# A change to a kernel

A Trainium2 kernel in raw Bass. Each change is traced through the code before it is run; then its result is given, and at the end why.

## The kernel

This version passes the check below. Parts that the changes do not touch are left out, as marked.

~~~python
import concourse.bass as bass
from concourse import mybir
from contextlib import ExitStack
F32 = mybir.dt.float32
BF16 = mybir.dt.bfloat16
ALU = mybir.AluOpType
ACT = mybir.ActivationFunctionType
AX_X = mybir.AxisListType.X
EPS = 1e-5
ROUND = 1.5 * 2.0 ** 23
QMAX = 127.0
def started(value):
    return not isinstance(value, int) or value > 0
# ... lines 14 to 17 left out
def attention_block(nc, x, ctx, g_xattn, wq, wk, wv, wo, gq, gk, x1):
    B, SQ, DM = x.shape
    _, SK, DC = ctx.shape
    D = gq.shape[0]
    INNER = wq.shape[1]
    H = INNER // D
    P = 128
    PAIRS = B // 2
    QT = 2 * SQ
    G = 4
    NG = H // G
    UNITS = 2 * NG
    CM = DM // P
    CC = DC // P
    KVT = -(-SK // P)
    KV = [min(P, SK - t * P) for t in range(KVT)]
    SKP = SK + SK % 2
    NT = DM // P
    ctx_rows = ctx.rearrange("b s d -> (b s) d")
    x_rows = x.rearrange("b s d -> (b s) d")
    def shared_uses(prefetch):
# ... lines 39 to 53 stand in the diff
                  + [("q", NG, h) for h in range(G)] + [("qss", NG)])
    AT_FIRST = {k: n for n, k in enumerate(first_uses)}
# ... lines 56 to 59 left out
    def use(i, key):
        if isinstance(i, int) and i < 0:
            return AT_FIRST[key], AT_FIRST[key] % 2
# ... lines 63 to 68 stand in the diff
        def sem(name):
            return stack.enter_context(nc.semaphore(name))
        wk_hi, wk_lo = sb("wk_hi", [P, CC, INNER], BF16), sb("wk_lo", [P, CC, INNER], BF16)
        wq_hi, wq_lo = sb("wq_hi", [P, CM, INNER], BF16), sb("wq_lo", [P, CM, INNER], BF16)
        wv_hi, wv_lo = sb("wv_hi", [P, CC, INNER], BF16), sb("wv_lo", [P, CC, INNER], BF16)
# ... lines 74 to 76 left out
        khat = work[:, 0:2 * KVT * G * D].rearrange("p (u t n) -> p u t n", u=2, t=KVT)
        ksq = work[:, 2 * KVT * G * D:2 * KVT * G * D + 2 * G * D].rearrange("p (s n) -> p s n", s=2)
        assert 2 * KVT * G * D + 2 * G * D <= 2 * INNER
        ctx_raw = sb("ctx_raw", [P, 2, KVT, DC], F32)
        nat_hi, nat_lo = sb("nat_hi", [P, 2, KVT, DC], BF16), sb("nat_lo", [P, 2, KVT, DC], BF16)
        ctxT_hi, ctxT_lo = sb("ctxT_hi", [P, 2, CC, SKP], BF16), sb("ctxT_lo", [P, 2, CC, SKP], BF16)
        xin = sb("xin", [SQ, 2, DM], F32)
        xT_hi, xT_lo = sb("xT_hi", [P, CM, QT], BF16), sb("xT_lo", [P, CM, QT], BF16)
# ... lines 85 to 91 stand in the diff
        yT = sb("yT", [P, NT, QT], F32)
        xres = sb("xres", [SQ, 2, DM], F32)
        ident, ones = sb("ident", [P, P], F32), sb("ones", [P, 2], F32)
        minus_half = sb("minus_half", [P, 8], F32)
        g_row = sb("g_row", [P, 3], F32)
        gqk, gate = sb("gqk", [P, 1], F32), sb("gate", [P, 1], F32)
# ... lines 98 to 104 stand in the diff
            return stack.enter_context(nc.psum_tensor(name, [P, 512], F32))
        keys_ps = [bank(f"keys_ps{n}") for n in range(2)]
        turn_ps = [bank(f"turn_ps{n}") for n in range(2)]
        score_ps = [bank(f"score_ps{n}") for n in range(2)]
# ... lines 109 to 112 left out
        consts_ready, ident_zero, small_in = sem("consts_ready"), sem("ident_zero"), sem("small_in")
# ... lines 114 to 123 left out
        turned, turn_hi, turn_lo = sem("turned"), sem("turn_hi"), sem("turn_lo")
        scored, nmax_done, nbias_done = sem("scored"), sem("nmax_done"), sem("nbias_done")
        exp_done, rden_done, prob_done = sem("exp_done"), sem("rden_done"), sem("prob_done")
        shared_done, shared_free = sem("shared_done"), sem("shared_free")
        ctxT_hi_done, xT_hi_done, u_hi_done = sem("ctxT_hi_done"), sem("xT_hi_done"), sem("u_hi_done")
        q_hi_done, q_sq_done, o_hi_done = sem("q_hi_done"), sem("q_sq_done"), sem("o_hi_done")
        qvar_done, qrs_done = sem("qvar_done"), sem("qrs_done")
# ... lines 131 to 142 left out
        def _(sp):
# ... lines 144 to 156 left out
            def store(i, b):
                sp.wait_ge(shared_free, use(i, ("yt", b))[0] + 1)
# ... lines 159 to 168 left out
            with sp.Fori(0, PAIRS - 1) as i:
                for b in range(2):
                    sp.wait_ge(ctxT_hi_done, (i * 2 + b + 1) * CC)
# ... lines 172 to 180 left out
            for b in range(2):
                store(PAIRS - 1, b)
            for b in range(2):
                sp.wait_ge(x1_out[b], PAIRS * 16)
        @block.tensor
        def _(eng):
            pe = nc.tensor
# ... lines 188 to 194 stand in the diff
                out = keys_ps[(KVT * u + t) % 2][0:KV[t], :]
                for c in range(CC):
                    cols = slice(t * P, t * P + KV[t])
                    last = product(pe, out, ctxT_hi[:, b, c, cols], ctxT_lo[:, b, c, cols],
                                   wk_hi[:, c, hg * 512:(hg + 1) * 512], wk_lo[:, c, hg * 512:(hg + 1) * 512],
# ... lines 200 to 206 stand in the diff
                    eng.wait_ge(turn_lo, n - 1)
                for t in range(KVT):
                    last = pe.transpose(turn_ps[h % 2][:, t * P:t * P + KV[t]],
# ... lines 210 to 217 stand in the diff
                product(pe, score_ps[h % 2][0:SQ, 0:SK], qT_hi[:, h, qs], qT_lo[:, h, qs],
# ... lines 219 to 234 stand in the diff
                for t in range(KVT):
                    cols, rows = slice(c * P, (c + 1) * P), slice(0, KV[t])
                    last = product(pe, shared_ps[k][:, 0:G * SQ], nat_hi[rows, b, t, cols], nat_lo[rows, b, t, cols],
                                   pT_hi[rows, t, :], pT_lo[rows, t, :], t == 0, t == KVT - 1)
                last.then_inc(shared_done, 1)
            def turn_ctx(i, b):
                for c in range(CC):
                    n, k = use(i, ("ctx", b, c))
                    if c == 0:
                        eng.wait_ge(ctx_in[b], (i + 2) * 32)
                    if started(n - 1):
                        eng.wait_ge(shared_free, n - 1)
                    for t in range(KVT):
                        last = pe.transpose(shared_ps[k][:, t * P:t * P + KV[t]],
                                            ctx_raw[0:KV[t], b, t, c * P:(c + 1) * P], ident[0:KV[t], 0:KV[t]])
                    last.then_inc(shared_done, 1)
            def turn_x(i, b):
                n, k = use(i, ("x", b))
                eng.wait_ge(xhat_ready, (i + 1) * 2 + b + 1)
                if started(n - 1):
                    eng.wait_ge(shared_free, n - 1)
                for c in range(CM):
                    last = pe.transpose(shared_ps[k][:, c * SQ:(c + 1) * SQ],
                                        xin[:, b, c * P:(c + 1) * P], ident[0:SQ, 0:SQ])
                last.then_inc(shared_done, 1)
            def queries(i, hg):
                w = hg % NG
                for h in range(G):
                    n, k = use(i, ("q", hg, h))
                    if hg == NG and h == 0:
                        eng.wait_ge(shared_free, use(i, ("x", 1))[0] + 1)
                    if started(n - 1):
                        eng.wait_ge(shared_free, n - 1)
                    cols = slice((w * G + h) * D, (w * G + h + 1) * D)
                    for c in range(CM):
# ... lines 270 to 279 stand in the diff
                                         qsq[:, h, b * SQ:(b + 1) * SQ], ones[:, 0:1], start=True, stop=True)
                last.then_inc(shared_done, 1)
            def heads_out(i, hg):
                for h in range(G):
                    n, k = use(i, ("o", hg, h))
                    if h == 0:
                        eng.wait_ge(shared_free, use(i, ("u", 2 * hg + 1, CC - 1))[0] + 1)
                    if started(n - 1):
                        eng.wait_ge(shared_free, n - 1)
                    cols = slice((hg * G + h) * D, (hg * G + h + 1) * D)
                    for c in range(CC):
                        last = product(pe, shared_ps[k][:, 0:QT], wv_hi[:, c, cols], wv_lo[:, c, cols],
                                       uT_hi[:, c, h, :], uT_lo[:, c, h, :], c == 0, c == CC - 1)
                    last.then_inc(shared_done, 1)
            def project(i):
                for m in range(NT):
                    n, k = use(i, ("y", m))
                    if started(n - 1):
                        eng.wait_ge(shared_free, n - 1)
                    for h in range(H):
                        if m == 0 and h == H - 1:
                            eng.wait_ge(shared_free, use(i, ("o", NG - 1, G - 1))[0] + 1)
                        last = product(pe, shared_ps[k][:, 0:QT], wo_hi[:, h, m * P:(m + 1) * P],
                                       wo_lo[:, h, m * P:(m + 1) * P], oT_hi[:, h, :], oT_lo[:, h, :],
                                       h == 0, h == H - 1)
                    last.then_inc(shared_done, 1)
                for b in range(2):
                    n, k = use(i, ("yt", b))
                    eng.wait_ge(shared_free, use(i, ("y", NT - 1))[0] + 1)
                    if started(n - 1):
                        eng.wait_ge(shared_free, n - 1)
                    for m in range(NT):
                        last = pe.transpose(shared_ps[k][0:SQ, m * P:(m + 1) * P],
                                            yT[:, m, b * SQ:(b + 1) * SQ], ident[:, :])
# ... lines 314 to 354 stand in the diff
        @block.scalar
        def _(eng):
            act = nc.scalar
            def copy(out, in_):
                return act.activation(out, in_, ACT.Copy)
            def square_keys(i, u, t):
                n = i * (UNITS * KVT) + (KVT * u + t)
                k = (KVT * u + t) % 2
# ... lines 363 to 384 stand in the diff
                eng.wait_ge(shared_done, n + 1)
                copy(uT_hi[:, c, :, (u % 2) * SQ:(u % 2 + 1) * SQ],
                     shared_ps[k][:, 0:G * SQ].rearrange("p (h q) -> p h q", h=G)).then_inc(u_hi_done, 1)
            def turn_ctx_hi(i, b):
                for c in range(CC):
                    n, k = use(i, ("ctx", b, c))
                    eng.wait_ge(shared_done, n + 1)
                    copy(ctxT_hi[:, b, c, 0:SK], shared_ps[k][:, 0:SK]).then_inc(ctxT_hi_done, 1)
# ... lines 393 to 397 left out
            def queries_hi(i, hg):
                for h in range(G):
                    n, k = use(i, ("q", hg, h))
                    eng.wait_ge(shared_done, n + 1)
                    act.activation(qsq[:, h, :], shared_ps[k][:, 0:QT], ACT.Square).then_inc(q_sq_done, 1)
                    act.activation(qT_hi[:, h, :], shared_ps[k][:, 0:QT], ACT.Copy,
                                   scale=gqk[:, 0:1]).then_inc(q_hi_done, 1)
            def heads_out_hi(i, hg):
                for h in range(G):
                    n, k = use(i, ("o", hg, h))
                    eng.wait_ge(shared_done, n + 1)
# ... lines 409 to 441 stand in the diff
            for n, (src, hi, lo) in enumerate(pieces):
# ... lines 443 to 454 stand in the diff
        @block.vector
        def _(eng):
# ... lines 457 to 459 left out
            def sum_keys(i, u, t):
                n = i * (UNITS * KVT) + (KVT * u + t)
                k = (KVT * u + t) % 2
                eng.wait_ge(ksq_done, n + 1)
                dve.tensor_reduce(kss[0:KV[t], k, :], ksq[0:KV[t], k, :].rearrange("p (h d) -> p h d", h=G),
                                  AX_X, ALU.add).then_inc(kss_done, 1)
            def scale_keys(i, u, t):
                n = i * (UNITS * KVT) + (KVT * u + t)
                k = (KVT * u + t) % 2
                eng.wait_ge(krs_done, n + 1)
                rs = krs[0:KV[t], k, :].unsqueeze(2).broadcast_to([KV[t], G, D])
                dve.tensor_tensor(khat[0:KV[t], u % 2, t, :].rearrange("p (h d) -> p h d", h=G),
# ... lines 472 to 497 stand in the diff
                eng.wait_ge(u_hi_done, i * (UNITS * CC) + (u * CC + c + 1))
                cols = slice((u % 2) * SQ, (u % 2 + 1) * SQ)
                low(uT_lo[:, c, :, cols], shared_ps[k][:, 0:G * SQ].rearrange("p (h q) -> p h q", h=G),
                    uT_hi[:, c, :, cols]).then_inc(shared_free, 1)
            def turn_ctx_lo(i, b):
                for c in range(CC):
                    n, k = use(i, ("ctx", b, c))
                    eng.wait_ge(ctxT_hi_done, ((i + 1) * 2 + b) * CC + c + 1)
                    low(ctxT_lo[:, b, c, 0:SK], shared_ps[k][:, 0:SK],
                        ctxT_hi[:, b, c, 0:SK]).then_inc(shared_free, 1)
            def turn_x_lo(i, b):
# ... lines 509 to 511 left out
                low(xT_lo[:, :, cols], shared_ps[k][:, 0:CM * SQ].rearrange("p (c q) -> p c q", c=CM),
                    xT_hi[:, :, cols]).then_inc(shared_free, 1)
            def x_stats(i, b):
                eng.wait_ge(x_in[b], (i + 2) * 16)
                dve.bn_stats(ln_st[:, b, :], xin[:, b, :]).then_inc(ln_st_done, 1)
                eng.wait_ge(ln_st_done, (i + 1) * 2 + b + 1)
                eng.sem_inc(dve_passed, 1)
                dve.bn_aggr(ln_mv[:, b, :], ln_st[:, b, :]).then_inc(ln_mv_done, 1)
            def queries_lo(i, hg):
                for h in range(G):
                    n, k = use(i, ("q", hg, h))
                    eng.wait_ge(q_hi_done, (i * NG + hg) * G + h + 1)
# ... lines 524 to 529 stand in the diff
                                  ALU.add).then_inc(shared_free, 1)
            def heads_out_lo(i, hg):
                for h in range(G):
                    n, k = use(i, ("o", hg, h))
                    eng.wait_ge(o_hi_done, i * H + hg * G + h + 1)
                    low(oT_lo[:, hg * G + h, :], shared_ps[k][:, 0:QT],
                        oT_hi[:, hg * G + h, :]).then_inc(shared_free, 1)
            def residual(i):
                for m in range(NT):
                    n, k = use(i, ("y", m))
                    eng.wait_ge(shared_done, n + 1)
                    dve.tensor_copy(yT[:, m, :], shared_ps[k][:, 0:QT]).then_inc(shared_free, 1)
                for b in range(2):
# ... lines 543 to 545 left out
                    dve.scalar_tensor_tensor(out=xres[:, b, :], in0=shared_ps[k][0:SQ, :], scalar=gate[0:SQ, 0:1],
                                             in1=xres[:, b, :], op0=ALU.mult,
# ... lines 548 to 590 stand in the diff
            dve.tensor_tensor(gqk[:, :], g_row[:, 0:1], g_row[:, 1:2], ALU.mult).then_inc(gqk_ready, 1)
            turn_ctx_lo(-1, 0), turn_ctx_lo(-1, 1), turn_x_lo(-1, 0), turn_x_lo(-1, 1)
            for n, (src, hi, lo) in enumerate(pieces):
                eng.wait_ge(w_hi_done, n + 1)
# ... lines 595 to 607 stand in the diff
        @block.gpsimd
        def _(eng):
            pool = nc.gpsimd
            def key_scale(i, u, t):
                n = i * (UNITS * KVT) + (KVT * u + t)
                k = (KVT * u + t) % 2
                eng.wait_ge(kss_done, n + 1)
                eng.sem_inc(pool_passed, 1)
                pool.tensor_scalar(kvar[0:KV[t], k, :], kss[0:KV[t], k, :], 1.0 / D, EPS,
                                   ALU.mult, ALU.add).then_inc(kvar_done, 1)
                eng.wait_ge(kvar_done, n + 1)
                pool.tensor_tensor(krs[0:KV[t], k, :], kvar[0:KV[t], k, :], minus_half[0:KV[t], 0:G],
                                   ALU.pow).then_inc(krs_done, 1)
# ... lines 621 to 627 stand in the diff
                eng.sem_inc(pool_passed, 1)
                pool.tensor_scalar(ln_var[:, b:b + 1], ln_mv[:, b, 1:2], EPS, None,
                                   ALU.add).then_inc(ln_var_done, 1)
                eng.wait_ge(ln_var_done, n)
                pool.tensor_tensor(ln_rstd[:, b:b + 1], ln_var[:, b:b + 1], minus_half[0:SQ, 0:1],
                                   ALU.pow).then_inc(ln_rstd_done, 1)
                eng.wait_ge(ln_rstd_done, n)
                eng.sem_inc(pool_passed, 1)
                pool.tensor_scalar(xin[:, b, :], xin[:, b, :], ln_mv[:, b, 0:1], ln_rstd[:, b:b + 1],
                                   ALU.subtract, ALU.mult).then_inc(xhat_ready, 1)
            def split_ctx(i, b):
                eng.wait_ge(ctx_in[b], (i + 2) * 32)
                eng.sem_inc(pool_passed, 1)
                if not (isinstance(i, int) and i < 0):
                    eng.wait_ge(shared_done, use(i, ("u", UNITS - 2 + b, CC - 1))[0] + 1)
                    eng.sem_inc(pool_passed, 1)
                for part, (rows, tiles) in enumerate(((P, slice(0, KVT - 1)), (KV[-1], slice(KVT - 1, KVT)))):
# ... lines 645 to 647 left out
                    last = pool.tensor_tensor(nat_lo[0:rows, b, tiles, :], raw, nat_hi[0:rows, b, tiles, :],
                                              ALU.subtract)
# ... lines 650 to 678 stand in the diff
def ffn_block(nc, x1, g_ffn, w_gate, w_up, w_down, out):
    TOK, DM = x1.shape
    F = w_gate.shape[0]
    P = 128
    TILES = TOK // P
    CM, FT = DM // P, F // P
    CH = 512
# ... lines 686 to 691 left out
    with ExitStack() as stack:
        def sb(name, shape, dt):
            return stack.enter_context(nc.sbuf_tensor(name, shape, dt))
# ... lines 695 to 700 left out
        ident, ones = sb("ident2", [P, P], F32), sb("ones2", [P, P], F32)
        minus_half = sb("minus_half2", [P, 1], F32)
# ... lines 703 to 722 left out
        small_in, gate_ready, consts_ready, ident_zero = (
# ... lines 724 to 767 left out
        def _(eng):
            pool = nc.gpsimd
            pool.memset(ident[:, :], 0.0).then_inc(ident_zero, 1)
            pool.memset(ones[:, :], 1.0).then_inc(consts_ready, 1)
            pool.memset(minus_half[:, :], -0.5).then_inc(consts_ready, 1)
            eng.wait_ge(ident_zero, 1)
            pool.affine_select(out=ident[:, :], in_=ident[:, :], compare_op=ALU.not_equal, fill=1.0, base=0,
                               pattern=[[-1, P]], channel_multiplier=1).then_inc(consts_ready, 1)
            eng.wait_ge(consts_ready, 3)
            def layernorm(t, s):
                eng.wait_ge(mv_done, t + 1)
                eng.sem_inc(pool_passed, 1)
                pool.tensor_scalar(var[:, :], mv[:, 1:2], EPS, None, ALU.add).then_inc(var_done, 1)
                eng.wait_ge(var_done, t + 1)
                pool.tensor_tensor(rstd[:, :], var[:, :], minus_half[:, :], ALU.pow).then_inc(rstd_done, 1)
                eng.wait_ge(rstd_done, t + 1)
                eng.sem_inc(pool_passed, 1)
                pool.tensor_scalar(xin[:, s, :], xin[:, s, :], mv[:, 0:1], rstd[:, 0:1],
                                   ALU.subtract, ALU.mult).then_inc(xhat_done, 1)
# ... lines 787 to 792 left out
        def _(eng):
# ... lines 794 to 798 left out
            for w in range(3):
                eng.wait_ge(tern, w + 1)
                for a in range(CM if w < 2 else FT):
                    for o in range(0, FT if w < 2 else CM, OB):
                        if started(n - 1):
                            eng.wait_ge(w_ready, n - 1)
                        for k in range(OB):
                            last = pe.transpose(turn_ps[n % 2][:, k * P:(k + 1) * P],
# ... lines 807 to 809 left out
            def turn_x(t, s):
# ... lines 811 to 813 left out
                for c in range(CM):
                    last = pe.transpose(x_ps[:, c * P:(c + 1) * P], xq[:, c * P:(c + 1) * P], ident[:, :])
                last.then_inc(xq_turned, 1)
            def gate_up(t, s):
                eng.wait_ge(xqT_done, t + 1)
                for f in range(FC):
                    for w, ps, free, done in ((gT, gate_ps, sil_done, gate_done), (uT, up_ps, hid_done, up_done)):
                        if started(t * FC + (f - 1)):
                            eng.wait_ge(free, t * FC + (f - 1))
                        for c in range(CM):
                            last = pe.matmul(ps[f % 2][:, :], xqT[:, s, c, :], w[:, c, f * CH:(f + 1) * CH],
# ... lines 825 to 907 left out
            def x_stats(t, s):
                eng.wait_ge(xin_in[s], (t - s) * 8 + 16)
                dve.bn_stats(st[:, :], xin[:, s, :]).then_inc(st_done, 1)
                eng.wait_ge(st_done, t + 1)
                eng.sem_inc(dve_passed, 1)
                dve.bn_aggr(mv[:, :], st[:, :]).then_inc(mv_done, 1)
# ... lines 914 to 986 left out
def build(nc, x, ctx, g_xattn, g_ffn, wq, wk, wv, wo, gq, gk, w_gate, w_up, w_down, out):
    B, SQ, DM = x.shape
# ... lines 989 to 1007 left out
~~~

## The check

Each version is built for the chip and then run in the instruction-level simulator with its race detector on. The run must end, and the outputs must be finite and agree with the reference within bounds. A version can fail by a data race, a semaphore race, a deadlock, NaN or inf, wrong values, a read of memory that it has not written, or a refusal by the build. The simulator fills memory that was never written with NaN and refuses most reads of bytes that still belong to an earlier tile.

## Change 1, to the kernel above

~~~diff
--- before.py
+++ after.py
@@ -39,15 +39,14 @@
         order = []
         for u in range(UNITS):
             order += [("u", u, c) for c in range(CC)]
+            if u % 2 == 0 and (u // 2 + 1 < NG or prefetch):
+                order += [("q", u // 2 + 1, h) for h in range(G)] + [("qss", u // 2 + 1)]
+            if u % 2 == 1:
+                order += [("o", u // 2, h) for h in range(G)]
+            if prefetch and u == UNITS - 4:
+                order += [("ctx", 0, c) for c in range(CC)]
             if prefetch and u == UNITS - 3:
-                order += [("ctx", 0, c) for c in range(CC)]
-            if prefetch and u == UNITS - 2:
                 order += [("ctx", 1, c) for c in range(CC)] + [("x", 0), ("x", 1)]
-            if u % 2 == 1:
-                hg = u // 2 + 1
-                if hg < NG or prefetch:
-                    order += [("q", hg, h) for h in range(G)] + [("qss", hg)]
-                order += [("o", hg - 1, h) for h in range(G)]
         order += [("y", n) for n in range(NT)] + [("yt", b) for b in range(2)]
         return order
     first_uses = ([("ctx", b, c) for b in range(2) for c in range(CC)] + [("x", 0), ("x", 1)]
@@ -63,6 +62,11 @@
         last = isinstance(i, int) and i == PAIRS - 1
         k = (AT_LAST if last else AT_LOOP)[key] + len(first_uses)
         return i * USES + k, k % 2
+    def prob_turn(i, u, h):
+        return i * (2 * G * UNITS) + (2 * G * (u + 1) + h)
+    def key_turn(i, u, h):
+        first = isinstance(i, int) and i < 0 and u == UNITS
+        return i * (2 * G * UNITS) + (2 * G * u - G + h) + (G if first else 0)
     with ExitStack() as stack:
         def sb(name, shape, dt):
             return stack.enter_context(nc.sbuf_tensor(name, shape, dt))
@@ -85,7 +89,7 @@
         qT_hi, qT_lo = sb("qT_hi", [P, G, QT], BF16), sb("qT_lo", [P, G, QT], BF16)
         qsq = sb("qsq", [P, G, QT], F32)
         kT_hi, kT_lo = sb("kT_hi", [P, G, SKP], BF16), sb("kT_lo", [P, G, SKP], BF16)
-        prob = sb("prob", [SQ, G, KVT * P], F32)
+        prob = sb("prob", [SQ, 2, G, KVT * P], F32)
         pT_hi, pT_lo = sb("pT_hi", [P, KVT, G * SQ], BF16), sb("pT_lo", [P, KVT, G * SQ], BF16)
         uT_hi, uT_lo = sb("uT_hi", [P, CC, G, QT], BF16), sb("uT_lo", [P, CC, G, QT], BF16)
         oT_hi, oT_lo = sb("oT_hi", [P, H, QT], BF16), sb("oT_lo", [P, H, QT], BF16)
@@ -98,7 +102,7 @@
         ln_st, ln_mv = sb("ln_st", [SQ, 2, 6], F32), sb("ln_mv", [SQ, 2, 2], F32)
         ln_var, ln_rstd = sb("ln_var", [SQ, 2], F32), sb("ln_rstd", [SQ, 2], F32)
         kss, kvar, krs = (sb(n, [P, 2, G], F32) for n in ("kss", "kvar", "krs"))
-        qvar, qrs = sb("qvar", [SQ, 2 * G], F32), sb("qrs", [SQ, 2 * G], F32)
+        qvar, qrs = sb("qvar", [SQ, 2 * G], F32), sb("qrs", [SQ, 2, 2 * G], F32)
         nmax, nbias = sb("nmax", [SQ, UNITS * G], F32), sb("nbias", [SQ, UNITS * G], F32)
         den, rden = sb("den", [SQ, UNITS * G], F32), sb("rden", [SQ, UNITS * G], F32)
         def bank(name):
@@ -188,7 +192,7 @@
             def keys(i, u, t):
                 v = u % UNITS
                 hg, b, n = v // 2, v % 2, i * (UNITS * KVT) + (KVT * u + t)
-                if u >= UNITS and t == 0:
+                if UNITS <= u < UNITS + 2 and t == 0:
                     eng.wait_ge(shared_free, use(i, ("ctx", b, CC - 1))[0] + 1)
                 if started(n - 1):
                     eng.wait_ge(khat_done, n - 1)
@@ -200,7 +204,7 @@
                                    c == 0, c == CC - 1)
                 last.then_inc(keys_done, 1)
             def turn_keys(i, u, h):
-                n = i * (2 * G * UNITS) + (2 * G * u + h)
+                n = key_turn(i, u, h)
                 if h == 0:
                     eng.wait_ge(khat_done, i * (UNITS * KVT) + KVT * (u + 1))
                 if started(n - 1):
@@ -210,8 +214,8 @@
                                         khat[0:KV[t], u % 2, t, h * D:(h + 1) * D], ident[0:KV[t], 0:KV[t]])
                 last.then_inc(turned, 1)
             def scores(i, u, h):
-                hg, b = u // 2, u % 2
-                eng.wait_ge(turn_lo, i * (2 * G * UNITS) + (2 * G * u + h + 1))
+                b = u % 2
+                eng.wait_ge(turn_lo, key_turn(i, u, h) + 1)
                 if h >= 2:
                     eng.wait_ge(exp_done, i * (UNITS * G) + (G * u + h - 1))
                 qs = slice(b * SQ, (b + 1) * SQ)
@@ -219,16 +223,16 @@
                         kT_hi[:, h, 0:SK], kT_lo[:, h, 0:SK], True, True).then_inc(scored, 1)
             def turn_probs(i, u, h):
                 eng.wait_ge(prob_done, i * (UNITS * G) + (G * u + h + 1))
-                eng.wait_ge(turn_lo, i * (2 * G * UNITS) + (2 * G * u + G + h - 1))
+                eng.wait_ge(turn_lo, prob_turn(i, u, h) - 1)
                 for t in range(KVT):
                     last = pe.transpose(turn_ps[h % 2][:, t * SQ:(t + 1) * SQ],
-                                        prob[:, h, t * P:(t + 1) * P], ident[0:SQ, 0:SQ])
+                                        prob[:, u % 2, h, t * P:(t + 1) * P], ident[0:SQ, 0:SQ])
                 last.then_inc(turned, 1)
             def mixed(i, u, c):
                 b = u % 2
                 if c == 0:
                     eng.wait_ge(nat_ready, i * 2 + b + 1)
-                    eng.wait_ge(turn_lo, i * (2 * G * UNITS) + (2 * G * u + 2 * G))
+                    eng.wait_ge(turn_lo, prob_turn(i, u, G - 1) + 1)
                 n, k = use(i, ("u", u, c))
                 if started(n - 1):
                     eng.wait_ge(shared_free, n - 1)
@@ -270,10 +274,10 @@
                         last = product(pe, shared_ps[k][:, 0:QT], wq_hi[:, c, cols], wq_lo[:, c, cols],
                                        xT_hi[:, c, :], xT_lo[:, c, :], c == 0, c == CM - 1)
                     last.then_inc(shared_done, 1)
+            def query_squares(i, hg):
                 n, k = use(i, ("qss", hg))
                 eng.wait_ge(q_sq_done, (i * NG + hg + 1) * G)
-                if started(n - 1):
-                    eng.wait_ge(shared_free, n - 1)
+                eng.wait_ge(shared_free, n - 1)
                 for b in range(2):
                     for h in range(G):
                         last = pe.matmul(shared_ps[k][0:SQ, b * G + h:b * G + h + 1],
@@ -314,41 +318,52 @@
                     last.then_inc(shared_done, 1)
             def pair(i, last_pair):
                 for u in range(UNITS):
-                    ahead2, ahead1 = u + 2 < UNITS or not last_pair, u + 1 < UNITS or not last_pair
-                    scores(i, u, 0), scores(i, u, 1)
-                    if ahead2:
-                        keys(i, u + 2, 0)
-                    scores(i, u, 2), scores(i, u, 3)
-                    if ahead2:
-                        keys(i, u + 2, 1)
+                    ahead1, ahead2, ahead3 = (u + k < UNITS or not last_pair for k in (1, 2, 3))
+                    more_queries = u % 2 == 0 and (u // 2 + 1 < NG or not last_pair)
                     turn_probs(i, u, 0), turn_probs(i, u, 1)
-                    if ahead2:
-                        keys(i, u + 2, 2)
+                    if ahead3:
+                        keys(i, u + 3, 0)
                     turn_probs(i, u, 2), turn_probs(i, u, 3)
                     if ahead1:
-                        turn_keys(i, u + 1, 0), turn_keys(i, u + 1, 1)
+                        scores(i, u + 1, 0), scores(i, u + 1, 1)
+                    if ahead3:
+                        keys(i, u + 3, 1)
                     mixed(i, u, 0)
+                    if ahead2:
+                        turn_keys(i, u + 2, 0), turn_keys(i, u + 2, 1)
                     if ahead1:
-                        turn_keys(i, u + 1, 2), turn_keys(i, u + 1, 3)
+                        scores(i, u + 1, 2), scores(i, u + 1, 3)
                     mixed(i, u, 1)
+                    if more_queries:
+                        queries(i, u // 2 + 1)
+                    if ahead2:
+                        turn_keys(i, u + 2, 2), turn_keys(i, u + 2, 3)
+                    if ahead3:
+                        keys(i, u + 3, 2)
+                    if more_queries:
+                        query_squares(i, u // 2 + 1)
+                    if u % 2 == 1:
+                        heads_out(i, u // 2)
+                    if not last_pair and u == UNITS - 4:
+                        turn_ctx(i, 0)
                     if not last_pair and u == UNITS - 3:
-                        turn_ctx(i, 0)
-                    if not last_pair and u == UNITS - 2:
                         turn_ctx(i, 1), turn_x(i, 0), turn_x(i, 1)
-                    if u % 2 == 1:
-                        if u // 2 + 1 < NG or not last_pair:
-                            queries(i, u // 2 + 1)
-                        heads_out(i, u // 2)
                 project(i)
             eng.wait_ge(consts_ready, 4)
             turn_ctx(-1, 0), turn_ctx(-1, 1), turn_x(-1, 0), turn_x(-1, 1)
             eng.wait_ge(w_lo_done, len(pieces))
-            for u in range(UNITS, UNITS + 2):
+            for u in range(UNITS, UNITS + 3):
                 for t in range(KVT):
                     keys(-1, u, t)
-            queries(-1, NG)
+                if u == UNITS:
+                    queries(-1, NG), query_squares(-1, NG)
+                if u == UNITS + 1:
+                    for h in range(G):
+                        turn_keys(-1, UNITS, h)
             for h in range(G):
-                turn_keys(-1, UNITS, h)
+                scores(-1, UNITS, h)
+            for h in range(G):
+                turn_keys(-1, UNITS + 1, h)
             with eng.Fori(0, PAIRS - 1) as i:
                 pair(i, False)
             pair(PAIRS - 1, True)
@@ -363,22 +378,23 @@
                 eng.wait_ge(keys_done, n + 1)
                 act.activation(ksq[0:KV[t], k, :], keys_ps[k][0:KV[t], :], ACT.Square).then_inc(ksq_done, 1)
             def turn_keys_hi(i, u, h):
-                eng.wait_ge(turned, i * (2 * G * UNITS) + (2 * G * u + h + 1))
+                eng.wait_ge(turned, key_turn(i, u, h) + 1)
                 copy(kT_hi[:, h, 0:SK], turn_ps[h % 2][:, 0:SK]).then_inc(turn_hi, 1)
             def turn_probs_hi(i, u, h):
-                eng.wait_ge(turned, i * (2 * G * UNITS) + (2 * G * u + G + h + 1))
+                eng.wait_ge(turned, prob_turn(i, u, h) + 1)
                 copy(pT_hi[:, :, h * SQ:(h + 1) * SQ],
                      turn_ps[h % 2][:, 0:KVT * SQ].rearrange("p (t q) -> p t q", t=KVT)).then_inc(turn_hi, 1)
             def softmax_exp(i, u, h):
-                col, r = G * u + h, (u % 2) * G + h
-                eng.wait_ge(nbias_done, i * (UNITS * G) + (col + 1))
-                act.activation(prob[:, h, 0:SK], score_ps[h % 2][0:SQ, 0:SK], ACT.Exp,
-                               bias=nbias[:, col:col + 1], scale=qrs[:, r:r + 1],
+                v = u % UNITS
+                col, r = G * v + h, (v % 2) * G + h
+                eng.wait_ge(nbias_done, i * (UNITS * G) + (G * u + h + 1))
+                act.activation(prob[:, v % 2, h, 0:SK], score_ps[h % 2][0:SQ, 0:SK], ACT.Exp,
+                               bias=nbias[:, col:col + 1], scale=qrs[:, v // 2 % 2, r:r + 1],
                                accum_out=den[:, col:col + 1]).then_inc(exp_done, 1)
             def normalise(i, u, h):
-                col = G * u + h
-                eng.wait_ge(rden_done, i * (UNITS * G) + (col + 1))
-                act.activation(prob[:, h, 0:SK], prob[:, h, 0:SK], ACT.Copy,
+                col = G * (u % UNITS) + h
+                eng.wait_ge(rden_done, i * (UNITS * G) + (G * u + h + 1))
+                act.activation(prob[:, u % 2, h, 0:SK], prob[:, u % 2, h, 0:SK], ACT.Copy,
                                scale=rden[:, col:col + 1]).then_inc(prob_done, 1)
             def mixed_hi(i, u, c):
                 n, k = use(i, ("u", u, c))
@@ -409,33 +425,38 @@
                     copy(oT_hi[:, hg * G + h, :], shared_ps[k][:, 0:QT]).then_inc(o_hi_done, 1)
             def pair(i, last_pair):
                 for u in range(UNITS):
-                    ahead2, ahead1 = u + 2 < UNITS or not last_pair, u + 1 < UNITS or not last_pair
-                    softmax_exp(i, u, 0), softmax_exp(i, u, 1)
-                    if ahead2:
-                        square_keys(i, u + 2, 0)
-                    normalise(i, u, 0), normalise(i, u, 1)
-                    softmax_exp(i, u, 2), softmax_exp(i, u, 3)
-                    if ahead2:
-                        square_keys(i, u + 2, 1)
-                    normalise(i, u, 2), normalise(i, u, 3)
+                    ahead1, ahead2, ahead3 = (u + k < UNITS or not last_pair for k in (1, 2, 3))
+                    more_queries = u % 2 == 0 and (u // 2 + 1 < NG or not last_pair)
                     turn_probs_hi(i, u, 0), turn_probs_hi(i, u, 1)
-                    if ahead2:
-                        square_keys(i, u + 2, 2)
+                    if ahead3:
+                        square_keys(i, u + 3, 0)
                     turn_probs_hi(i, u, 2), turn_probs_hi(i, u, 3)
                     if ahead1:
-                        turn_keys_hi(i, u + 1, 0), turn_keys_hi(i, u + 1, 1)
+                        softmax_exp(i, u + 1, 0), softmax_exp(i, u + 1, 1)
+                    if ahead3:
+                        square_keys(i, u + 3, 1)
+                    if ahead1:
+                        normalise(i, u + 1, 0), normalise(i, u + 1, 1)
                     mixed_hi(i, u, 0)
+                    if ahead2:
+                        turn_keys_hi(i, u + 2, 0), turn_keys_hi(i, u + 2, 1)
                     if ahead1:
-                        turn_keys_hi(i, u + 1, 2), turn_keys_hi(i, u + 1, 3)
+                        softmax_exp(i, u + 1, 2), softmax_exp(i, u + 1, 3)
                     mixed_hi(i, u, 1)
+                    if ahead1:
+                        normalise(i, u + 1, 2), normalise(i, u + 1, 3)
+                    if more_queries:
+                        queries_hi(i, u // 2 + 1)
+                    if ahead2:
+                        turn_keys_hi(i, u + 2, 2), turn_keys_hi(i, u + 2, 3)
+                    if ahead3:
+                        square_keys(i, u + 3, 2)
+                    if u % 2 == 1:
+                        heads_out_hi(i, u // 2)
+                    if not last_pair and u == UNITS - 4:
+                        turn_ctx_hi(i, 0)
                     if not last_pair and u == UNITS - 3:
-                        turn_ctx_hi(i, 0)
-                    if not last_pair and u == UNITS - 2:
                         turn_ctx_hi(i, 1), turn_x_hi(i, 0), turn_x_hi(i, 1)
-                    if u % 2 == 1:
-                        if u // 2 + 1 < NG or not last_pair:
-                            queries_hi(i, u // 2 + 1)
-                        heads_out_hi(i, u // 2)
             eng.wait_ge(small_in, 48)
             act.activation(gate[:, :], g_row[:, 2:3], ACT.Tanh).then_inc(gate_ready, 1)
             turn_ctx_hi(-1, 0), turn_ctx_hi(-1, 1), turn_x_hi(-1, 0), turn_x_hi(-1, 1)
@@ -443,12 +464,19 @@
                 eng.wait_ge(w_in[n % 2], 16 * (n // 2 + 1))
                 copy(hi, staged(n, hi)).then_inc(w_hi_done, 1)
             eng.wait_ge(gqk_ready, 1)
-            for u in range(UNITS, UNITS + 2):
+            for u in range(UNITS, UNITS + 3):
                 for t in range(KVT):
                     square_keys(-1, u, t)
-            queries_hi(-1, NG)
+                if u == UNITS:
+                    queries_hi(-1, NG)
+                if u == UNITS + 1:
+                    for h in range(G):
+                        turn_keys_hi(-1, UNITS, h)
             for h in range(G):
-                turn_keys_hi(-1, UNITS, h)
+                softmax_exp(-1, UNITS, h)
+                normalise(-1, UNITS, h)
+            for h in range(G):
+                turn_keys_hi(-1, UNITS + 1, h)
             with eng.Fori(0, PAIRS - 1) as i:
                 pair(i, False)
             pair(PAIRS - 1, True)
@@ -472,26 +500,27 @@
                                   keys_ps[k][0:KV[t], :].rearrange("p (h d) -> p h d", h=G),
                                   rs, ALU.mult).then_inc(khat_done, 1)
             def turn_keys_lo(i, u, h):
-                eng.wait_ge(turn_hi, i * (2 * G * UNITS) + (2 * G * u + h + 1))
+                eng.wait_ge(turn_hi, key_turn(i, u, h) + 1)
                 low(kT_lo[:, h, 0:SK], turn_ps[h % 2][:, 0:SK], kT_hi[:, h, 0:SK]).then_inc(turn_lo, 1)
             def turn_probs_lo(i, u, h):
-                eng.wait_ge(turn_hi, i * (2 * G * UNITS) + (2 * G * u + G + h + 1))
+                eng.wait_ge(turn_hi, prob_turn(i, u, h) + 1)
                 cols = slice(h * SQ, (h + 1) * SQ)
                 low(pT_lo[:, :, cols], turn_ps[h % 2][:, 0:KVT * SQ].rearrange("p (t q) -> p t q", t=KVT),
                     pT_hi[:, :, cols]).then_inc(turn_lo, 1)
             def row_max(i, u, h):
-                col, r = G * u + h, (u % 2) * G + h
+                v = u % UNITS
+                col, r, n = G * v + h, (v % 2) * G + h, i * (UNITS * G) + (G * u + h + 1)
                 if h == 0:
                     eng.wait_ge(qrs_done, i * NG + u // 2 + 1)
-                eng.wait_ge(scored, i * (UNITS * G) + (col + 1))
+                eng.wait_ge(scored, n)
                 dve.tensor_reduce(nmax[:, col:col + 1], score_ps[h % 2][0:SQ, 0:SK], AX_X, ALU.max,
                                   negate=True).then_inc(nmax_done, 1)
-                eng.wait_ge(nmax_done, i * (UNITS * G) + (col + 1))
-                dve.tensor_tensor(nbias[:, col:col + 1], nmax[:, col:col + 1], qrs[:, r:r + 1],
+                eng.wait_ge(nmax_done, n)
+                dve.tensor_tensor(nbias[:, col:col + 1], nmax[:, col:col + 1], qrs[:, v // 2 % 2, r:r + 1],
                                   ALU.mult).then_inc(nbias_done, 1)
             def row_sum(i, u, h):
-                col = G * u + h
-                eng.wait_ge(exp_done, i * (UNITS * G) + (col + 1))
+                col = G * (u % UNITS) + h
+                eng.wait_ge(exp_done, i * (UNITS * G) + (G * u + h + 1))
                 dve.reciprocal(rden[:, col:col + 1], den[:, col:col + 1]).then_inc(rden_done, 1)
             def mixed_lo(i, u, c):
                 n, k = use(i, ("u", u, c))
@@ -524,6 +553,7 @@
                     dve.scalar_tensor_tensor(out=qT_lo[:, h, :], in0=shared_ps[k][:, 0:QT], scalar=gqk[:, 0:1],
                                              in1=qT_hi[:, h, :], op0=ALU.mult,
                                              op1=ALU.subtract).then_inc(shared_free, 1)
+            def query_squares_out(i, hg):
                 n, k = use(i, ("qss", hg))
                 eng.wait_ge(shared_done, n + 1)
                 dve.tensor_scalar(qvar[:, :], shared_ps[k][0:SQ, 0:2 * G], D * EPS, None,
@@ -548,43 +578,48 @@
                                              op1=ALU.add).then_inc(shared_free, 1)
             def pair(i, last_pair):
                 for u in range(UNITS):
-                    ahead2, ahead1 = u + 2 < UNITS or not last_pair, u + 1 < UNITS or not last_pair
-                    row_max(i, u, 0), row_max(i, u, 1)
-                    row_sum(i, u, 0), row_sum(i, u, 1)
+                    ahead1, ahead2, ahead3 = (u + k < UNITS or not last_pair for k in (1, 2, 3))
+                    more_queries = u % 2 == 0 and (u // 2 + 1 < NG or not last_pair)
+                    turn_probs_lo(i, u, 0), turn_probs_lo(i, u, 1)
+                    if ahead3:
+                        sum_keys(i, u + 3, 0)
+                    turn_probs_lo(i, u, 2), turn_probs_lo(i, u, 3)
+                    if ahead1:
+                        row_max(i, u + 1, 0), row_max(i, u + 1, 1)
+                    if ahead3:
+                        scale_keys(i, u + 3, 0)
+                    if ahead1:
+                        row_sum(i, u + 1, 0), row_sum(i, u + 1, 1)
+                    if ahead3:
+                        sum_keys(i, u + 3, 1)
+                    mixed_lo(i, u, 0)
                     if ahead2:
-                        sum_keys(i, u + 2, 0)
-                    row_max(i, u, 2), row_max(i, u, 3)
+                        turn_keys_lo(i, u + 2, 0), turn_keys_lo(i, u + 2, 1)
+                    if ahead3:
+                        scale_keys(i, u + 3, 1)
+                    if ahead1:
+                        row_max(i, u + 1, 2), row_max(i, u + 1, 3)
+                    mixed_lo(i, u, 1)
+                    if ahead1:
+                        row_sum(i, u + 1, 2), row_sum(i, u + 1, 3)
+                    if more_queries:
+                        queries_lo(i, u // 2 + 1)
                     if ahead2:
-                        scale_keys(i, u + 2, 0)
-                    row_sum(i, u, 2), row_sum(i, u, 3)
-                    if ahead2:
-                        sum_keys(i, u + 2, 1)
-                    turn_probs_lo(i, u, 0)
-                    if ahead2:
-                        scale_keys(i, u + 2, 1)
-                    turn_probs_lo(i, u, 1)
-                    if ahead2:
-                        sum_keys(i, u + 2, 2)
-                    turn_probs_lo(i, u, 2)
-                    if ahead2:
-                        scale_keys(i, u + 2, 2)
-                    turn_probs_lo(i, u, 3)
-                    if ahead1:
-                        turn_keys_lo(i, u + 1, 0), turn_keys_lo(i, u + 1, 1)
-                    mixed_lo(i, u, 0)
-                    if ahead1:
-                        turn_keys_lo(i, u + 1, 2), turn_keys_lo(i, u + 1, 3)
-                    mixed_lo(i, u, 1)
-                    if not last_pair and u in (3, 4):
-                        x_stats(i, u - 3)
+                        turn_keys_lo(i, u + 2, 2), turn_keys_lo(i, u + 2, 3)
+                    if ahead3:
+                        sum_keys(i, u + 3, 2)
+                    if more_queries:
+                        query_squares_out(i, u // 2 + 1)
+                    if u % 2 == 1:
+                        heads_out_lo(i, u // 2)
+                    if ahead3:
+                        scale_keys(i, u + 3, 2)
+                    if not last_pair and u in (2, 3):
+                        x_stats(i, u - 2)
+                    if not last_pair and u == UNITS - 4:
+                        turn_ctx_lo(i, 0)
                     if not last_pair and u == UNITS - 3:
-                        turn_ctx_lo(i, 0)
-                    if not last_pair and u == UNITS - 2:
                         turn_ctx_lo(i, 1), turn_x_lo(i, 0), turn_x_lo(i, 1)
-                    if u % 2 == 1:
-                        if u // 2 + 1 < NG or not last_pair:
-                            queries_lo(i, u // 2 + 1)
-                        heads_out_lo(i, u // 2)
                 residual(i)
             x_stats(-1, 0), x_stats(-1, 1)
             eng.wait_ge(small_in, 48)
@@ -595,13 +630,20 @@
                 low(lo, staged(n, hi), hi).then_inc(w_lo_done, 1)
             eng.wait_ge(gqk_ready, 1)
             eng.wait_ge(gate_ready, 1)
-            for u in range(UNITS, UNITS + 2):
+            for u in range(UNITS, UNITS + 3):
                 for t in range(KVT):
                     sum_keys(-1, u, t)
                     scale_keys(-1, u, t)
-            queries_lo(-1, NG)
+                if u == UNITS:
+                    queries_lo(-1, NG), query_squares_out(-1, NG)
+                if u == UNITS + 1:
+                    for h in range(G):
+                        turn_keys_lo(-1, UNITS, h)
             for h in range(G):
-                turn_keys_lo(-1, UNITS, h)
+                row_max(-1, UNITS, h)
+                row_sum(-1, UNITS, h)
+            for h in range(G):
+                turn_keys_lo(-1, UNITS + 1, h)
             with eng.Fori(0, PAIRS - 1) as i:
                 pair(i, False)
             pair(PAIRS - 1, True)
@@ -621,7 +663,7 @@
             def query_scale(i, hg):
                 n, k = use(i, ("qss", hg))
                 eng.wait_ge(shared_free, n + 1)
-                pool.tensor_tensor(qrs[:, :], qvar[:, :], minus_half[0:SQ, :], ALU.pow).then_inc(qrs_done, 1)
+                pool.tensor_tensor(qrs[:, hg % 2, :], qvar[:, :], minus_half[0:SQ, :], ALU.pow).then_inc(qrs_done, 1)
             def layernorm(i, b):
                 n = (i + 1) * 2 + b + 1
                 eng.wait_ge(ln_mv_done, n)
@@ -650,29 +692,31 @@
                 last.then_inc(nat_ready, 1)
             def pair(i, last_pair):
                 for u in range(UNITS):
-                    ahead2 = u + 2 < UNITS or not last_pair
-                    if ahead2:
-                        key_scale(i, u + 2, 0), key_scale(i, u + 2, 1), key_scale(i, u + 2, 2)
-                    if not last_pair and u in (3, 4):
-                        layernorm(i, u - 3)
-                    if u % 2 == 1 and (u // 2 + 1 < NG or not last_pair):
+                    ahead1, ahead2, ahead3 = (u + k < UNITS or not last_pair for k in (1, 2, 3))
+                    more_queries = u % 2 == 0 and (u // 2 + 1 < NG or not last_pair)
+                    if ahead3:
+                        key_scale(i, u + 3, 0), key_scale(i, u + 3, 1), key_scale(i, u + 3, 2)
+                    if more_queries:
                         query_scale(i, u // 2 + 1)
+                    if not last_pair and u in (2, 3):
+                        layernorm(i, u - 2)
                     if not last_pair and u >= UNITS - 2:
                         split_ctx(i, u - (UNITS - 2))
             pool.memset(ident[:, :], 0.0).then_inc(ident_zero, 1)
             pool.memset(ones[:, :], 1.0).then_inc(consts_ready, 1)
             pool.memset(minus_half[:, :], -0.5).then_inc(consts_ready, 1)
-            pool.memset(prob[:, :, SK:KVT * P], 0.0).then_inc(consts_ready, 1)
+            pool.memset(prob[:, :, :, SK:KVT * P], 0.0).then_inc(consts_ready, 1)
             eng.wait_ge(ident_zero, 1)
             pool.affine_select(out=ident[:, :], in_=ident[:, :], compare_op=ALU.not_equal, fill=1.0, base=0,
                                pattern=[[-1, P]], channel_multiplier=1).then_inc(consts_ready, 1)
             eng.wait_ge(consts_ready, 4)
             layernorm(-1, 0), layernorm(-1, 1)
             split_ctx(-1, 0), split_ctx(-1, 1)
-            for u in range(UNITS, UNITS + 2):
+            for u in range(UNITS, UNITS + 3):
                 for t in range(KVT):
                     key_scale(-1, u, t)
-            query_scale(-1, NG)
+                if u == UNITS:
+                    query_scale(-1, NG)
             with eng.Fori(0, PAIRS - 1) as i:
                 pair(i, False)
             pair(PAIRS - 1, True)
~~~

### Trace

1. The diff, in order:
- `shared_uses`: the `q`/`qss` keys move to even units, `o` stays on odd units, `ctx` 0 moves to UNITS-4, and `ctx` 1 and `x` to UNITS-3.
- New `prob_turn` and `key_turn` index the stream counted by `turned`, `turn_hi` and `turn_lo` (banks `turn_ps`).
- `prob` gains a slot by unit parity, `qrs` a slot by head group.
- Tensor: the `keys` wait is narrowed, turn indices change, `query_squares` is split out, and `pair` and the prologue are reordered. Scores run one unit ahead, key turns two, keys three.
- Scalar, vector: the same reorder; statistics columns become `u % UNITS`.
- GpSimd: `qrs[:, hg % 2, :]`, `key_scale` at u+3, `query_scale` on even units, `layernorm` at u 2 and 3, a wider memset of `prob`.

2. Shared order. Is the issue order equal to `shared_uses`? On an even u: two `mixed`, then `queries`, then `query_squares`; the list has u, q, qss. On an odd u: `mixed`, then `heads_out`; the list has u, o. `turn_ctx(i, 0)` comes at the end of u = UNITS-4, and `turn_ctx(i, 1)`, `turn_x` at the end of UNITS-3 after `heads_out`, as listed. The three engines keep this order, with key work that uses other banks in between. The prologue runs q then qss, as in `first_uses`. The numbering matches.

3. Turn numbers, prologue and first trips (G = 4, so 2*G = 8; U stands for UNITS). `key_turn(-1, U, h)` = -8U + 8U - 4 + h + 4 = h, giving 0..3. `key_turn(-1, U+1, h)` = -8U + 8U + 8 - 4 + h, giving 4..7. In pair 0, u = 0: `prob_turn` = 8 + h, giving 8..11; `turn_keys(0, 2, h)` = 16 - 4 + h, giving 12..15. For u = 1 the probabilities take 16..19 and keys of unit 3 take 20..23. Every trip adds eight and the issue order agrees.

4. Turn numbers across the loop edge. At the end of a non-last pair, u = U-1 issues `turn_keys(i, U+1, h)` = 8Ui + 8U + 4 + h. The next pair begins with `prob_turn(i+1, 0, h)` = 8U(i+1) + 8 + h, which is the next number. The middle is contiguous.

5. Turn numbers in the last pair. Write base = 8U(PAIRS-1). Does skipping key turns leave a hole? `ahead2` is `u + 2 < UNITS or not last_pair`. At u = U-3 it holds, and keys of unit U-1 take base + 8U - 12 + h + 0, in full: 8(U-1) - 4 + h = 8U - 12 + h. At u = U-2 the probabilities take base + 8(U-1) + h = base + 8U - 8 .. base + 8U - 5. `ahead2` is then False (U < U fails), so the four turns base + 8U - 4 .. base + 8U - 1 are never issued by any engine. The completed count after unit U-2 is base + 8U - 4.

6. Check of that count by addition: the prologue gives 8, earlier pairs give 8U each (base in total), units 0 to U-3 of the last pair give 8(U-2), and unit U-2 gives 4. The sum is base + 8 + 8U - 16 + 4 = base + 8U - 4, agreeing with step 5.

7. What unit U-1 then waits for. Tensor runs `turn_probs(i, U-1, 0)`: after the `prob_done` wait comes `eng.wait_ge(turn_lo, prob_turn(i, u, h) - 1)`, and `prob_turn(PAIRS-1, U-1, 0)` = base + 8U. The wait asks for base + 8U - 1, while `turn_lo` can reach only base + 8U - 4. Does another engine raise it meanwhile? `turn_lo` rises in `turn_keys_lo` and `turn_probs_lo`. Vector's next such call is `turn_probs_lo(i, U-1, 0)`, waiting `turn_hi` >= base + 8U + 1; Scalar's is `turn_probs_hi`, waiting `turned` >= base + 8U + 1; and `turned` needs the stuck transpose. All three stop. With hundreds of counts the exact U does not matter: the shortfall is three for any U of 2 or more. `prob_turn` has no branch for the last pair; only `key_turn` has one, for the prologue. The old numbering put probabilities right after the same unit's keys, so its only skipped turns were after the final probabilities.

8. Could an earlier race come first? `prob`: `softmax_exp(u+1)` writes slot (u+1) % 2, while `turn_probs(u)` reads the other. Reuse of a slot follows `turn_probs_hi` of the earlier unit on the same Scalar queue, which waited `turned`. The zero tail is memset over both slots before `consts_ready` reaches 4, which Tensor waits for. Closed.

9. `score_ps`: `scores(i, u+1, 0)` and head 1 carry no `exp_done` wait. They follow `turn_probs(u, 3)`, whose `prob_done` wait covers unit u's exponentials of heads 2 and 3. The prologue is the first use. Closed.

10. `kT`: head h of unit u+2 is turned after `scores(u+1, h)` on Tensor, and its copy waits for `turned`; the Trainium skill says matmuls complete in program order, so the old keys have been read. `khat` slot (u+3) % 2 was read by `turn_keys(u+1)` in unit u-1, and Vector passed `turn_keys_lo(u+1, 3)` before `scale_keys(u+3, 0)`. Both close.

11. `qrs` and `qvar`: group hg+1 goes to the other `qrs` slot while unit u+1 still uses hg. The overwrite of `qvar` follows `row_max`'s `qrs_done` wait for the preceding group, so the GpSimd read is finished. `qT` for the next group is written after `scores(u+1, 3)`. `keys(U+2, 0)` needs no fresh `ctx` wait, since `keys(U, 0)` on the same queue already waited for that side's transposes.

12. Waiting order in a middle unit: `keys(u+3, 1)` asks `khat_done` only for tiles two back; Vector's `scale_keys` follows GpSimd's `key_scale`, which needs only `sum_keys` placed earlier on Vector. `scores` heads 2 and 3 wait for exponentials of heads 0 and 1, already ahead on Scalar. No cycle appears before the last pair. SP's loads are in lines left out, so their exact timing is not judged.

13. Forecast: the buffers moved by the change are ordered through the loop, and the kernel advances to the last unit of the last pair. There `turn_lo` is three counts short on every schedule, with nothing left that could raise it, so a hang is certain and ranks above any possible fault elsewhere.

Verdict before the run: it deadlocks (chance of passing: 3 in 100).

### Result

The version deadlocked.

~~~text
DeadlockException: Deadlock detected!
simulate(): machine quiescent with 33 timeline(s) still parked — deadlock:
  core 0 I-187: parked on SemWait { wait: SyncWait { sync_type: semaphore, id: 142, ant_name: Some("shared_free"), wait_mode: sem_ge_imm, wait_value: Some(1023), wait_reg: None }, receive_overhead_ns: 0 }
  core 0 I-2995: parked on SemWait { wait: SyncWait { sync_type: semaphore, id: 134, ant_name: Some("turn_lo"), wait_mode: sem_ge_imm, wait_value: Some(1023), wait_reg: None }, receive_overhead_ns: 29 }
  core 0 I-4392: parked on SemWait { wait: SyncWait { sync_type: semaphore, id: 132, ant_name: Some("turned"), wait_mode: sem_ge_imm, wait_value: Some(1025), wait_reg: None }, receive_overhead_ns: 8 }
[cut]
~~~

## Trying a fix

Step 7 found this fault. Its base + 8U - 1 is the printed `turn_lo` 1023 and its base + 8U + 1 is `turned` 1025; the `shared_free` line is likely the final store waiting downstream. The last unit's `prob_turn` must drop the G skipped key turns. The list is cut.

~~~diff
--- before.py
+++ after.py
@@ -64,5 +64,6 @@
         return i * USES + k, k % 2
     def prob_turn(i, u, h):
-        return i * (2 * G * UNITS) + (2 * G * (u + 1) + h)
+        final = isinstance(i, int) and i == PAIRS - 1 and u == UNITS - 1
+        return i * (2 * G * UNITS) + (2 * G * (u + 1) + h) - (G if final else 0)
     def key_turn(i, u, h):
         first = isinstance(i, int) and i < 0 and u == UNITS
~~~

The last four probability turns now start at base + 8U - 4, the count already completed. All `prob_turn` callers on Tensor, Scalar and Vector share the correction, and `mixed` then waits for base + 8U, which the fourth turn supplies. Bank reuse still waits for the turn two back. No buffer grows. The remaining risk is a race or wrong value in the never-reached tail; its buffers and shared numbering look ordered. Chance of passing: 91 in 100.

The patched version passed the check.

The run confirms that the build ends without deadlock or race and with right values in the simulator; it was not run on a chip. The patch cures the fault: it corrects the numbers of four turns, adds no wait and gives up no overlap and no part of the change. That the parked `shared_free` wait is the final store stays a guess, since `USES` and the shapes are in lines left out. The printed code shows no other place to mend.

## Why change 1 failed

The code itself gives the rule: each wait must name a count that issued increments reach. Before the change, the only turns left out in the last pair lay after the final probabilities, so plain numbering had no hole ahead of a use. A chip would hang too, as the same waits cannot be met; the Trainium skill's page on debugging hangs names unsatisfiable semaphore waits as a usual cause. Not run on a chip.

The trace in hindsight. The forecast was right, and steps 5 to 7 decided it. The patched version changes only `prob_turn` and passes, which agrees with the closures of steps 2 and 8 to 12 in the simulator. Step 12 left SP's loads unjudged because their lines are left out; the run shows no fault in them. The trace named no second fault, and none appeared.

To carry over. When a pipeline is deepened and turns on a shared counter are numbered by a closed formula, recount the last trips, where guards such as `ahead2` drop increments ahead of uses that remain, and compare the reachable count with each later wait.
